# A change to a kernel

A Trainium2 kernel in Tile for eight cores. Each change is traced through the code before it is run; then its result is given, and at the end why.

## The inputs

From the reference program:

~~~python
kernel_name = 'mk_macaron_d1_jaxref_r8_b209a5'
~~~

The reference program's inputs, by name, type and shape, before any split over the cores:

~~~text
L0_attn_hidden_states: bfloat16 [4, 256, 256]
L0_attn_Wq: bfloat16 [256, 256]
L0_attn_Wk: bfloat16 [256, 256]
L0_attn_Wv: bfloat16 [256, 256]
L0_attn_Wo: bfloat16 [256, 256]
L0_attn_learnable_bias: bfloat16 [32, 128]
L0_attn_softmax_offset: bfloat16 [32]
L0_ffn_gate_w: bfloat16 [64, 256]
L0_ffn_w_gate: bfloat16 [64, 256, 176]
L0_ffn_w_up: bfloat16 [64, 256, 176]
L0_ffn_w_down: bfloat16 [64, 176, 256]
L0_ffn_sw_gate: bfloat16 [256, 352]
L0_ffn_sw_up: bfloat16 [256, 352]
L0_ffn_sw_down: bfloat16 [352, 256]
~~~

## The kernel

This version passes the check below. Parts that the changes do not touch are left out, as marked.

~~~python
import numpy as np
import ml_dtypes
import concourse.bass as bass
from concourse import mybir
BF = mybir.dt.bfloat16
F32 = mybir.dt.float32
FR = mybir.dt.float32r
# ... lines 8 to 13 stand in the diff
def input_shard_spec():
    return {
        "L0_ffn_w_gate": (ALL, None, None),
        "L0_ffn_w_up": (ALL, None, None),
# ... lines 18 to 22 left out
def _constants():
    bf = ml_dtypes.bfloat16
    t = np.arange(128)
    tri = (t[:, None] < t[None, :]).astype(np.float32) - BIG * np.eye(128, dtype=np.float32)
    ceo = np.broadcast_to((t[None, :] >= 64), (128, 128)).astype(np.float32)
    coe = np.broadcast_to((t[:, None] < 64), (128, 128)).astype(np.float32)
# ... lines 29 to 31 left out
    sel = np.zeros((64, 16, 128), np.float32)
# ... lines 33 to 35 left out
    sel = sel.reshape(64, 2048).astype(bf)
# ... lines 37 to 57 left out
    return cb, sel, cf, a2.reshape(8, 128, 2048).astype(bf), rope, tt.astype(bf)
def kernel(tc, ins, outs):
    nc = tc.nc
    groups = [list(range(8))]
    x_d, out = ins["L0_attn_hidden_states"], outs[0]
    cb_n, sel_n, cf_n, a2_n, rope_n, tt_n = _constants()
    cb_d, sel_d, cf_d = nc.inline_tensor(cb_n, "c_cb"), nc.inline_tensor(sel_n, "c_sel"), nc.inline_tensor(cf_n, "c_cf")
# ... lines 65 to 71 stand in the diff
            return pb.tile([128, 1024], F32, name="ps2")
        x_all = wp.tile([128, 8, 256], BF, name="x_all")
        xv = x_d.rearrange("b (q p) h -> p b q h", q=4)
        xt = x_all[:].rearrange("p (b two) h -> p b two h", two=2)
        gw = wp.tile([64, 256], BF, name="gw")
        cb = wp.tile([128, 898], BF, name="cb")
        cf = wp.tile([128, 149], F32, name="cf")
        nc.sync.dma_start(out=xt[0:64, :, 0, :], in_=xv[:, :, 0, :])
        nc.scalar.dma_start(out=gw[:], in_=ins["L0_ffn_gate_w"][:, :])
# ... lines 81 to 85 left out
        wz = wp.tile([128, 512], BF, name="wz")
        nc.vector.memset(wz[:], 0.0)
        def warm(n, rhs=None):
            t = ps2()
            rhs = wz[:] if rhs is None else rhs
            for i in range(n):
                nc.tensor.matmul(t[:, 0:rhs.free_size()], rhs[:, 0:128] if False else wz[:, 0:128], rhs, start=True, stop=True)
        warm(8)
        pid_s = nc.sync.snap(nc.sync.partition_id())
        pid_v = nc.vector.snap(nc.vector.partition_id())
        half_s = nc.sync.snap(pid_s % 2)
        oth_v = nc.vector.snap((pid_v // 2) * 2 + ((pid_v % 2) * -1 + 1))
# ... lines 98 to 113 stand in the diff
        nc.sync.dma_start(out=sel[:], in_=sel_d[:, :])
        swdb = wp.tile([88, 4, 256], BF, name="swdb")
        nc.sync.dma_start(out=swdb[:], in_=ins["L0_ffn_sw_down"].rearrange("(c p) i -> p c i", c=4))
# ... lines 117 to 131 stand in the diff
        nc.vector.tensor_scalar(out=gmean[:], in0=gsum[:], scalar1=1.0 / 256, scalar2=None, op0=OP.mult)
        gc = sp.tile([64, 256], F32, name="gc")
        nc.vector.tensor_scalar(out=gc[:], in0=gw[:], scalar1=gmean[:], scalar2=None, op0=OP.subtract)
        gch = sp.tile([64, 256], BF, name="gch")
        nc.vector.tensor_copy(out=gch[:], in_=gc[:])
        gcl = sp.tile([64, 256], BF, name="gcl")
        nc.vector.tensor_tensor(out=gcl[:], in0=gc[:], in1=gch[:], op=OP.subtract)
# ... lines 139 to 180 stand in the diff
        def layernorm(dst, src, tag):
            st = sp.tile([128, 6], F32, name="st" + tag)
            mv = sp.tile([128, 2], F32, name="mv" + tag)
            nc.vector.bn_stats(out=st[:], in_=src)
            nc.vector.bn_aggr(out=mv[:], in_=st[:])
# ... lines 186 to 192 stand in the diff
            pcv = pc[:, 0:64].rearrange("p (r e) -> p r e", r=8)
            pc4 = pc[:, 0:64].rearrange("p (b two e) -> p b two e", two=2, e=8)
            m4 = mown[:].rearrange("p (b two) e -> p b two e", two=2)
            mm = [(pcv, tri, mown[:]),
                  (pc4[:, :, 0, :], ceo, m4[:, :, 1, :]),
                  (pc4[:, :, 1, :], coe, m4[:, :, 0, :])]
            for s in range(1, 4):
                for h in range(2):
# ... lines 201 to 206 stand in the diff
            io = iota.rearrange("p (c e) -> p c e", e=8).unsqueeze(1)
            for q in range(4):
                D = sp.tile([128, 2, 32, 8], BF, name="D%s%d" % (tag, q), tag="D%d" % q)
                nc.vector.tensor_tensor(out=D[:], in0=pos[:, 2 * q:2 * q + 2, :].unsqueeze(2).broadcast_to([128, 2, 32, 8]),
# ... lines 211 to 246 stand in the diff
            for r in range(8):
# ... lines 248 to 253 stand in the diff
            nc.vector.tensor_copy(out=bTr[:, 0], in_=gxr[:, 0])
            nc.scalar.copy(out=bTr[:, 1], in_=gxr[:, 1])
            sl = None
            pl = ps()
            if first:
                psr = ps()
                for r in range(8):
# ... lines 261 to 266 stand in the diff
                sl = sp.tile([128, 2, 2], F32, name="sl")
                nc.vector.tensor_copy(out=sl[:], in_=ps4)
# ... lines 269 to 283 stand in the diff
                n = 0
                for hc in range(2):
                    for v in vs:
# ... lines 287 to 323 stand in the diff
            nc.vector.reduce_sum(wsl[:], pk[:], axis=AX.X)
            nc.vector.reciprocal(out=sm[:], in_=sm[:])
            nc.vector.tensor_tensor(out=wsl[:], in0=wsl[:], in1=sm[:], op=OP.mult)
            if first:
                nc.vector.tensor_tensor(out=wsl[:], in0=wsl[:], in1=hr[:, :, 1], op=OP.mult)
            ys = []
# ... lines 330 to 342 stand in the diff
                ys.append(y)
            return ys
        def gather(srcs, width, tag):
            alls = [sp.tile([128, 8, width], BF, name="all%s%d" % (tag, i)) for i in range(len(srcs))]
            with tc.collective(replica_groups=groups, shared_outs=[a[:] for a in alls], sems=len(srcs)) as cc:
                incs = []
                for a, s_, sem in zip(alls, srcs, cc.sems):
                    incs.append(cc.remote_dma_broadcast_einops(a[:], s_, remote_sem=sem, repeat="R p f -> S p R f"))
# ... lines 351 to 379 stand in the diff
                for c in range(4):
                    nc.tensor.matmul(pcs[i], hsT[:, c, 128 * i:128 * i + 128], swd_[:, c, :], start=(c == 0), stop=False)
            for k in range(nk):
                for i in range(nt):
                    for r in range(8):
# ... lines 385 to 443 stand in the diff
        h1 = half_s * 128
        for o, dst, delta in (
            (0, bt0[0:64, :, 0:64, :], 0), (1, bt0[64:128, :, 0:64, :], h1 - 64),
            (0, bt0[0:64, :, 64:128, :], h1 * -1 + 192), (1, bt0[64:128, :, 64:128, :], 128),
            (0, bt1[0:64], 0), (1, bt1[64:128], h1 * -1 + 64),
# ... lines 449 to 466 stand in the diff
        xn1 = sp.tile([128, 2, 256], F32, name="xn1")
        pt = ps()
        pt3 = pt[:].rearrange("p (c s) -> p c s", c=2)
# ... lines 470 to 472 left out
        for i in range(2):
            nc.vector.scalar_tensor_tensor(out=x1[:, i, :], in0=pcA[i][:, 0:256], scalar=0.25, in1=xo[:, i, :], op0=OP.mult, op1=OP.add)
            layernorm(xn1[:, i, :], x1[:, i, :], "t%d" % i)
            for hc in range(2):
                nc.tensor.transpose(pt3[:, hc, 128 * i:128 * i + 128], xn1[:, i, 128 * hc:128 * hc + 128], identf)
            src = pt3[:, :, 128 * i:128 * i + 128].rearrange("p c (b t) -> p c b t", b=2)
            for hc in range(2):
                dh = kv(x1h[:])[:, hc, :, i, ::-1]
                nc.scalar.copy(out=dh, in_=src[:, hc])
                nc.vector.tensor_tensor(out=kv(x1l[:])[:, hc, :, i, ::-1], in0=src[:, hc], in1=dh, op=OP.subtract)
        cs_k = rope[:].rearrange("p (v t) -> p v t", v=2)
        cs_q = rope[:].rearrange("p (v b o t) -> p v b o t", v=2, b=2, o=2)[:, :, :, 0, ::-1]
        qsb = sp.tile([128, 2, 2, 2, 64], F32, name="qsb", bufs=1)
        qr = sp.tile([128, 2, 2, 64], F32, name="qr")
# ... lines 487 to 493 stand in the diff
                n = 0
                for xh in (x1h, x1l):
                    for hc in range(2):
                        nc.tensor.matmul(pq4[:, v], W[:, hc, 128 * dc:128 * dc + 128], kv(xh[:])[:, hc, :, 0, ::-1], start=(n == 0), stop=(n == 3))
                        n += 1
            pk_ = ps()
            pk3 = pk_[:].rearrange("p (v t) -> p v t", v=2)
            for v, W in enumerate((wT[:, 1], wR[:, 1])):
                n = 0
                for xh in (x1h, x1l):
                    for hc in range(2):
                        nc.tensor.matmul(pk3[:, v, :], W[:, hc, 128 * dc:128 * dc + 128], xh[:, hc, :], start=(n == 0), stop=(n == 3))
                        n += 1
            nc.vector.tensor_tensor(out=qsb[:, dc], in0=pq4, in1=cs_q, op=OP.mult)
            nc.vector.tensor_tensor(out=qr[:, dc], in0=qsb[:, dc, 0], in1=qsb[:, dc, 1], op=OP.add)
            nc.vector.tensor_tensor(out=qe[:, dc], in0=qr[:, dc].rearrange("p b t -> p (b t)").unsqueeze(2).broadcast_to([128, 128, 4]),
# ... lines 510 to 515 stand in the diff
            n = 0
            for xh in (x1h, x1l):
                for hc in range(2):
                    nc.tensor.matmul(pv3[:, k, :], xh[:, hc, 128 * k:128 * k + 128], wT[:, 2, hc, :], start=(n == 0), stop=(n == 3))
# ... lines 520 to 550 stand in the diff
        pta3 = pta[:, 0:256].rearrange("p (c s) -> p c s", c=2)
        aoT = sp.tile([128, 2, 128], FR, name="aoT")
        pw2 = ps()
        for dc in range(2):
            hh = slice(16 * dc, 16 * dc + 16)
            nc.vector.tensor_tensor(out=den[:, hh], in0=po3[dc][:, :, 8], in1=eoff[:, hh], op=OP.add)
            nc.vector.reciprocal(out=den[:, hh], in_=den[:, hh])
            nc.scalar.copy(out=ao[:, hh, :], in_=po3[dc][:, :, 9:17])
            nc.vector.tensor_tensor(out=ao[:, hh, :], in0=po3[dc][:, :, 0:8], in1=ao[:, hh, :], op=OP.add)
            nc.vector.tensor_tensor(out=ao[:, hh, :], in0=ao[:, hh, :], in1=den[:, hh].unsqueeze(2).broadcast_to([128, 16, 8]), op=OP.mult)
            nc.tensor.transpose(pta3[:, dc, :], ao[:, hh, :].rearrange("p h d -> p (h d)"), identf)
            nc.scalar.copy(out=aoT[:, dc], in_=pta3[:, dc])
            nc.tensor.matmul(pw2[:, 0:256], aoT[:, dc, :], woT[:, dc, :], start=(dc == 0), stop=(dc == 1))
        x2 = sp.tile([128, 256], F32, name="x2")
        nc.vector.tensor_tensor(out=x2[:], in0=x1[:, 0, :], in1=pw2[:, 0:256], op=OP.add)
        pk2 = sp.tile([128, 320], BF, name="pk2")
# ... lines 567 to 587 stand in the diff
        nc.vector.scalar_tensor_tensor(out=x3[:], in0=pcB[:, 0:256], scalar=0.25, in1=x2[:], op0=OP.mult, op1=OP.add)
        (oa,) = gather([x3[:]], 256, "o")
        ov = out.rearrange("b (q p) h -> p b q h", q=4)
        ot = oa[:].rearrange("p (b two) h -> p b two h", two=2)
# ... lines 592 to 595 left out
~~~

## The check

Each version is built for the chip and then run in the instruction-level simulator with its race detector on. The run must end, and the outputs must be finite and agree with the reference within bounds. A version can fail by a data race, a semaphore race, a deadlock, NaN or inf, wrong values, a read of memory that it has not written, or a refusal by the build. The simulator fills memory that was never written with NaN and refuses most reads of bytes that still belong to an earlier tile. Tile gives a tile its slot at its first write; tiles of one tag take their slots in the order in which the code first writes them, while other ready work may be reordered; a deadlock over slots is found when the kernel is built.

## Change 1, to the kernel above

~~~diff
--- before.py
+++ after.py
@@ -8,6 +8,7 @@
 AF = mybir.ActivationFunctionType
 OP = mybir.AluOpType
 AX = mybir.AxisListType
+ET = mybir.EngineType
 BIG = 2048.0
 NEG = -30000.0
 ALL = ("core_a", "core_b", "hbm")
@@ -65,7 +66,8 @@
     a2_d, rope_d, tt_d = nc.inline_tensor(a2_n, "c_a2"), nc.inline_tensor(rope_n, "c_rope"), nc.inline_tensor(tt_n, "c_tt")
     tbl = nc.dram_tensor("bias_tbl", [8, 512, 4], BF)
     with tc.sbuf_pool(name="w", bufs=1) as wp, tc.sbuf_pool(name="s", bufs=1) as sp, \
-            tc.psum_pool(name="pa", bufs=4) as pa, tc.psum_pool(name="pb", bufs=2) as pb:
+            tc.psum_pool(name="pa", bufs=4) as pa, tc.psum_pool(name="pb", bufs=2) as pb, \
+            tc.manual_schedule(engines={ET.PE, ET.DVE, ET.Activation, ET.Pool}):
         def ps():
             return pa.tile([128, 512], F32, name="ps")
         def ps2():
@@ -98,16 +100,18 @@
         ident, tri, ones, ceo, coe = (cb[:, 128 * i:128 * i + 128] for i in range(5))
         iota, comb = cb[:, 640:896], cb[:4, 896:898]
         identf, cvec, mask4, maske = cf[:, 0:128], cf[:, 128:129], cf[:, 129:133], cf[:, 133:149]
-        wgu = wp.tile([128, 2, 8, 352], BF, name="wgu")
+        lb = wp.tile([32, 128], BF, name="lb")
+        nc.sync.dma_start(out=lb[:], in_=ins["L0_attn_learnable_bias"][:, :])
+        nc.sync.dma_start(out=tbl[:, :, :], in_=tt_d[:, :, :])
+        wgu = wp.tile([128, 2, 8, 2, 176], BF, name="wgu")
+        for j, nm in enumerate(("L0_ffn_w_gate", "L0_ffn_w_up")):
+            nc.sync.dma_start(out=wgu[:, j].rearrange("p e c i -> p e (c i)"), in_=ins[nm].rearrange("e (p c) i -> p e (c i)", c=2))
         wd = wp.tile([88, 2, 8, 256], BF, name="wd")
-        for nm, o in (("L0_ffn_w_gate", 0), ("L0_ffn_w_up", 176)):
-            for hc in range(2):
-                nc.sync.dma_start(out=wgu[:, hc, :, o:o + 176], in_=ins[nm].rearrange("e (c p) i -> c p e i", c=2)[hc])
-        swb = wp.tile([128, 2, 704], BF, name="swb")
-        nc.sync.dma_start(out=swb[:, :, 0:352], in_=ins["L0_ffn_sw_gate"].rearrange("(c p) i -> p c i", c=2))
-        nc.sync.dma_start(out=swb[:, :, 352:704], in_=ins["L0_ffn_sw_up"].rearrange("(c p) i -> p c i", c=2))
         for ic in range(2):
             nc.sync.dma_start(out=wd[:, ic], in_=ins["L0_ffn_w_down"].rearrange("e (c p) h -> c p e h", c=2)[ic])
+        swb = wp.tile([128, 2, 2, 352], BF, name="swb")
+        nc.sync.dma_start(out=swb[:, 0], in_=ins["L0_ffn_sw_gate"].rearrange("(p c) i -> p c i", c=2))
+        nc.sync.dma_start(out=swb[:, 1], in_=ins["L0_ffn_sw_up"].rearrange("(p c) i -> p c i", c=2))
         a2 = wp.tile([128, 8, 256], BF, name="a2")
         nc.sync.dma_start(out=a2[:], in_=a2_d[bass.ds(pid_s, 1), :, :].rearrange("a p (r c) -> p (a r) c", r=8))
         sel = wp.tile([64, 2048], BF, name="sel")
@@ -117,15 +121,24 @@
         wqkvo = wp.tile([128, 4, 2, 256], BF, name="wqkvo")
         for i, nm in enumerate(("Wq", "Wk", "Wv", "Wo")):
             nc.sync.dma_start(out=wqkvo[:, i], in_=ins["L0_attn_" + nm].rearrange("(c p) i -> p c i", c=2))
-        lb = wp.tile([32, 128], BF, name="lb")
-        nc.sync.dma_start(out=lb[:], in_=ins["L0_attn_learnable_bias"][:, :])
-        nc.sync.dma_start(out=tbl[:, :, :], in_=tt_d[:, :, :])
         rope = wp.tile([128, 512], F32, name="rope")
         nc.sync.dma_start(out=rope[:], in_=rope_d[bass.ds(pid_s, 1), :, :].rearrange("a p c -> p (a c)"))
         offb = wp.tile([128, 32], BF, name="offb")
         nc.sync.dma_start(out=offb[:], in_=ins["L0_attn_softmax_offset"][None, :].broadcast_to([128, 32]))
         mhalf = wp.tile([128, 8], F32, name="mhalf")
         nc.gpsimd.memset(mhalf[:], -0.5)
+        bigt = wp.tile([128, 1], F32, name="bigt")
+        nc.gpsimd.memset(bigt[:], BIG)
+        pfs, pls = [], []
+        for j in range(3):
+            pf = wp.tile([128, 1024], F32, name="pf%d" % j)
+            pl_ = wp.tile([128, 1024], BF, name="pl%d" % j)
+            nc.gpsimd.memset(pf[:, 0:256], 0.0)
+            nc.gpsimd.memset(pl_[:, 0:256], 0.0)
+            pfs.append(pf)
+            pls.append(pl_)
+        va = wp.tile([128, 2, 32, 18], BF, name="va")
+        nc.gpsimd.memset(va[:, :, :, 8:9], 1.0)
         gsum = sp.tile([64, 1], F32, name="gsum")
         nc.vector.reduce_sum(gsum[:], gw[:], axis=AX.X)
         gmean = sp.tile([64, 1], F32, name="gmean")
@@ -139,42 +152,58 @@
         pg = pa.tile([128, 2, 3, 64], BF, name="ps")
         for hc in range(2):
             for j, src in enumerate((gch, gcl, gw)):
-                nc.tensor.transpose(pg[:, hc, j, :], src[:, 128 * hc:128 * hc + 128], ident[:64, :64])
+                nc.tensor.transpose(pg[:, hc, j, :], src[:, hc::2], ident[:64, :64])
         gwT = wp.tile([128, 2, 3, 64], BF, name="gwT")
         nc.vector.tensor_copy(out=gwT[:], in_=pg[:])
         gwTf = wp.tile([128, 2, 64], F32, name="gwTf")
         maskA = sp.tile([128, 8, 64], BF, name="maskA")
         top8 = sp.tile([128, 8, 8], F32, name="top8")
-        mvx = sp.tile([128, 8, 2], F32, name="mvx")
-        plog = ps()
-        plog3 = plog[:].rearrange("p (r e) -> p r e", r=8)
+        mvx = sp.tile([128, 4, 2], F32, name="mvx")
+        sx = sp.tile([128, 4], F32, name="sx")
+        vx = sp.tile([128, 4], F32, name="vx")
+        sv = sp.tile([128, 8, 2], F32, name="sv")
         xT = sp.tile([128, 2, 4, 2, 128], BF, name="xT")
-        def xstat(r):
+        sve = sv[:].rearrange("p (b two) v -> p two b v", two=2)
+        def xstat(b):
             st = sp.tile([128, 6], F32, name="stx", bufs=2)
-            nc.vector.bn_stats(out=st[:], in_=x_all[:, r, :])
-            nc.vector.bn_aggr(out=mvx[:, r, :], in_=st[:])
+            nc.vector.bn_stats(out=st[:], in_=x_all[:, 2 * b, :])
+            nc.vector.bn_aggr(out=mvx[:, b, :], in_=st[:])
         order = [[0, 2, 4, 6], [1, 3, 5, 7]]
         for q in range(2):
             pt = pa.tile([128, 4, 2, 128], BF, name="ps")
             for j, r in enumerate(order[q]):
                 for hc in range(2):
-                    nc.tensor.transpose(pt[:, j, hc, :], x_all[:, r, 128 * hc:128 * hc + 128], ident)
+                    nc.tensor.transpose(pt[:, j, hc, :], x_all[:, r, hc::2], ident)
             nc.scalar.copy(out=xT[:, q, 0:2], in_=pt[:, 0:2])
             nc.vector.tensor_copy(out=xT[:, q, 2:4], in_=pt[:, 2:4])
+        plb = pa.tile([128, 32], BF, name="ps")
+        nc.tensor.transpose(plb[:], lb[:], ident[:32, :32])
+        lbT = sp.tile([128, 32], BF, name="lbT")
+        nc.scalar.copy(out=lbT[:], in_=plb[:])
+        xstat(0)
+        plogs = [ps(), ps()]
+        plog3 = [p[:, 0:256].rearrange("p (r e) -> p r e", r=4) for p in plogs]
         for q in range(2):
-            plog = ps()
-            plog3 = plog[:, 0:256].rearrange("p (r e) -> p r e", r=4)
             for j, r in enumerate(order[q]):
                 n = 0
                 for hc in range(2):
                     for v in range(2):
-                        nc.tensor.matmul(plog3[:, j, :], xT[:, q, j, hc, :], gwT[:, hc, v, :], start=(n == 0), stop=(n == 3))
+                        nc.tensor.matmul(plog3[q][:, j, :], xT[:, q, j, hc, :], gwT[:, hc, v, :], start=(n == 0), stop=(n == 3))
                         n += 1
+        warm(7, xT[:, 1, 2:4].rearrange("p a b c -> p (a b c)"))
+        scr = sp.tile([128, 256], F32, name="scr", bufs=2)
+        for b in range(4):
+            nc.scalar.activation(out=scr[:], in_=x_all[:, 2 * b + 1, :], func=AF.Copy, accum_out=sx[:, b:b + 1])
+        nc.gpsimd.tensor_scalar(out=sve[:, 1, :, 0], in0=sx[:], scalar1=-1.0 / 256, scalar2=None, op0=OP.mult)
+        for b in range(4):
+            nc.scalar.activation(out=scr[:], in_=x_all[:, 2 * b + 1, :], func=AF.Square, bias=sv[:, 2 * b + 1, 0:1], accum_out=vx[:, b:b + 1])
+        nc.gpsimd.tensor_scalar(out=sve[:, 1, :, 1], in0=vx[:], scalar1=1.0 / 256, scalar2=1e-5, op0=OP.mult, op1=OP.add)
+        nc.gpsimd.tensor_tensor(out=sve[:, 1, :, 1], in0=sve[:, 1, :, 1], in1=mhalf[:, 0:4], op=OP.pow)
+        for q in range(2):
             for j, r in enumerate(order[q]):
-                nc.vector.max(out=top8[:, r, :], in_=plog3[:, j, :])
+                nc.vector.max(out=top8[:, r, :], in_=plog3[q][:, j, :])
             v2 = lambda t: t.rearrange("p (b two) e -> p b two e", two=2)[:, :, q, :]
-            nc.vector.tensor_tensor(out=v2(maskA[:]), in0=plog3, in1=v2(top8[:])[:, :, 5:6].broadcast_to([128, 4, 64]), op=OP.is_ge)
-        warm(6, xT[:, 1, 2:4].rearrange("p a b c -> p (a b c)"))
+            nc.vector.tensor_tensor(out=v2(maskA[:]), in0=plog3[q], in1=v2(top8[:])[:, :, 5:6].broadcast_to([128, 4, 64]), op=OP.is_ge)
         def rstd_into(dst, var, n):
             nc.gpsimd.tensor_scalar(out=dst, in0=var, scalar1=1e-5, scalar2=None, op0=OP.add)
             nc.gpsimd.tensor_tensor(out=dst, in0=dst, in1=mhalf[:, 0:n], op=OP.pow)
@@ -186,7 +215,7 @@
             rs = sp.tile([128, 1], F32, name="rs" + tag)
             rstd_into(rs[:], mv[:, 1:2], 1)
             nc.vector.tensor_scalar(out=dst, in0=src, scalar1=mv[:, 0:1], scalar2=rs[:], op0=OP.subtract, op1=OP.mult)
-        def dispatch(mask, tag):
+        def dispatch(mask, tag, fill=None):
             mown = sp.tile([128, 8, 8], BF, name="mown" + tag)
             nc.vector.tensor_copy(out=mown[:], in_=mask[:, :, bass.ds(pid_v * 8, 8)])
             pc = ps()
@@ -201,6 +230,8 @@
                     mm.append((pc4[:, s:4, :, :], ones, m4[:, 0:4 - s, h:h + 1, :].broadcast_to([128, 4 - s, 2, 8])))
             for i, (o, l, r) in enumerate(mm):
                 nc.tensor.matmul(o, l, r, start=(i == 0), stop=(i == len(mm) - 1), skip_group_check=True)
+            if fill is not None:
+                fill()
             pos = sp.tile([128, 8, 8], BF, name="pos" + tag)
             nc.vector.tensor_scalar(out=pos[:], in0=pcv, scalar1=BIG, scalar2=None, op0=OP.add)
             Ds = []
@@ -211,36 +242,38 @@
                                         in1=io.broadcast_to([128, 2, 32, 8]), op=OP.is_equal)
                 Ds.append(D)
             return Ds
-        def combine_onehot(mask, nt, tag):
+        def onehot_pos(mask, nt, tag):
             pc = ps()
             n = 128 * nt
             for r in range(8):
                 nc.tensor.matmul(pc[:64, 0:n], mask[:, r, :], a2[:, r, 0:n], start=(r == 0), stop=(r == 7))
             posT = sp.tile([64, 256], BF, name="posT" + tag, tag="posT")
-            nc.vector.tensor_scalar(out=posT[:, 0:n], in0=pc[:64, 0:n], scalar1=BIG, scalar2=None, op0=OP.add)
+            nc.scalar.activation(out=posT[:, 0:n], in_=pc[:64, 0:n], func=AF.Identity, bias=bigt[:64])
             OT = sp.tile([128, 16, n], BF, name="OT" + tag, tag="OT")
+            return posT, OT
+        def onehot_part(posT, OT, nt, j_, on_act):
+            n = 128 * nt
             per = 512 // n
-            for j_, s in enumerate(range(0, 16, per)):
-                po = ps()
-                for j in range(per):
-                    nc.tensor.matmul(po[:, j * n:j * n + n], sel[:, 128 * (s + j):128 * (s + j) + 128], posT[:, 0:n], start=True, stop=True)
-                src = po[:]
-                if j_ % 2 == 0:
-                    rp = sp.tile([128, 512], BF, name="rp", bufs=2)
-                    nc.scalar.copy(out=rp[:], in_=po[:])
-                    src = rp[:]
-                nc.vector.tensor_scalar(out=OT[:, s:s + per, :], in0=src.rearrange("p (a b) -> p a b", a=per), scalar1=cvec, scalar2=None, op0=OP.is_equal)
-            return OT
+            s = j_ * per
+            po = ps()
+            for j in range(per):
+                nc.tensor.matmul(po[:, j * n:j * n + n], sel[:, 128 * (s + j):128 * (s + j) + 128], posT[:, 0:n], start=True, stop=True)
+            src = po[:]
+            if on_act:
+                rp = sp.tile([128, 512], BF, name="rp", bufs=2)
+                nc.scalar.copy(out=rp[:], in_=po[:])
+                src = rp[:]
+            nc.vector.tensor_scalar(out=OT[:, s:s + per, :], in0=src.rearrange("p (a b) -> p a b", a=per), scalar1=cvec, scalar2=None, op0=OP.is_equal)
         cs = wp.tile([128, 2, 352], F32, name="cs")
         def colsums():
             for k in range(2):
                 pcs = ps()
                 for hc in range(2):
                     for e4 in range(4):
-                        nc.tensor.matmul(pcs[32 * e4:32 * e4 + 32, 0:352], ones[:, 0:32], wgu[:, hc, 4 * k + e4, :],
+                        nc.tensor.matmul(pcs[32 * e4:32 * e4 + 32, 0:352], ones[:, 0:32], wgu[:, :, 4 * k + e4, hc, :],
                                          start=(hc == 0), stop=(hc == 1), tile_position=(0, 32 * e4))
                 nc.scalar.copy(out=cs[:, k, :], in_=pcs[:, 0:352])
-        def experts(Ds, xsrc, stat, tag):
+        def experts(Ds, xsrc, stat, tag, fills):
             first = stat is not None
             gx = ps()
             gx3 = gx[:].rearrange("p (c s) -> p c s", c=2)
@@ -248,6 +281,7 @@
                 for hc in range(2):
                     nc.tensor.matmul(gx3[:, hc, :], xsrc(r, hc), Ds[r // 2][:, r % 2].rearrange("p c e -> p (c e)"),
                                      start=(r == 0 and hc == 0), stop=(r == 7), skip_group_check=True)
+            fills[0]()
             bT = sp.tile([128, 2, 256], BF, name="bT" + tag)
             gxr = gx3.rearrange("p h (c e) -> p h e c", e=8)
             bTr = bT[:].rearrange("p h (e c) -> p h e c", e=8)
@@ -261,6 +295,7 @@
                     nc.tensor.matmul(psr[:4, 0:256], stat[:, r, :], Ds[r // 2][:, r % 2].rearrange("p c e -> p (c e)"), start=(r == 0), stop=(r == 7))
                 slr = sp.tile([4, 256], BF, name="slr")
                 nc.scalar.copy(out=slr[:].rearrange("p (e c) -> p e c", e=8), in_=psr[:4, 0:256].rearrange("p (c e) -> p e c", e=8))
+                colsums()
                 ps4 = pl[:, 128:132].rearrange("p (k v) -> p k v", k=2)
                 for k in range(2):
                     nc.tensor.matmul(ps4[:, k, :], slr[:, 128 * k:128 * k + 128], comb, start=True, stop=True)
@@ -269,15 +304,15 @@
                 hr = sp.tile([128, 2, 2], F32, name="hr")
                 nc.vector.tensor_scalar(out=hr[:, :, 0], in0=sl[:, :, 1], scalar1=0.5, scalar2=None, op0=OP.mult)
                 nc.vector.tensor_tensor(out=hr[:, :, 1], in0=sl[:, :, 1], in1=sl[:, :, 1], op=OP.mult)
-            pgu = []
+            pgb = ps2()
+            pgu = [pgb[:, 0:352], pgb[:, 512:864]]
             for k in range(2):
-                pgk = ps()
-                pgu.append(pgk)
                 for hc in range(2):
                     for e4 in range(4):
                         e = 4 * k + e4
-                        nc.tensor.matmul(pgk[32 * e4:32 * e4 + 32, 0:352], bT[:, hc, 32 * e:32 * e + 32], wgu[:, hc, e, :],
+                        nc.tensor.matmul(pgu[k][32 * e4:32 * e4 + 32, :], bT[:, hc, 32 * e:32 * e + 32], wgu[:, :, e, hc, :],
                                          start=(hc == 0), stop=(hc == 1), tile_position=(0, 32 * e4))
+            fills[1]()
             pl3 = pl[:, 0:128].rearrange("p (k e) -> p k e", k=2)
             vs = (0, 1) if first else (2,)
             for k in range(2):
@@ -287,37 +322,52 @@
                         nc.tensor.matmul(pl3[:, k, :], bT[:, hc, 128 * k:128 * k + 128], gwT[:, hc, v, :], start=(n == 0), stop=(n == 2 * len(vs) - 1), skip_group_check=True)
                         n += 1
             hdt = F32 if first else BF
-            ph = pa.tile([128, 2, 2, 128], hdt, name="ps")
-            hT = [sp.tile([88, 2, 2, 128], BF, name="hTh" + tag)]
-            if first:
-                hT.append(sp.tile([88, 2, 2, 128], BF, name="hTl"))
+            hTs = []
+            th = [sp.tile([128, 176], F32, name="th%s%d" % (tag, k), tag="th%d" % k) for k in range(2)]
+            hid = [sp.tile([128, 176], hdt, name="hid%s%d" % (tag, k)) for k in range(2)]
+            gu = []
             for k in range(2):
-                th = sp.tile([128, 176], F32, name="th" + tag, bufs=2)
-                hid = sp.tile([128, 176], hdt, name="hid" + tag, bufs=2)
                 if first:
-                    tgu = sp.tile([128, 352], F32, name="tgu", bufs=2)
-                    for a_ in (0, 176):
-                        nc.vector.scalar_tensor_tensor(out=tgu[:, a_:a_ + 176], in0=cs[:, k, a_:a_ + 176], scalar=sl[:, k, 0:1], in1=pgu[k][:, a_:a_ + 176], op0=OP.mult, op1=OP.add)
-                    g_, u_ = tgu[:, 0:176], tgu[:, 176:352]
-                    nc.scalar.activation(out=th[:], in_=g_, func=AF.Tanh, scale=hr[:, k, 0:1])
+                    tgu = sp.tile([128, 352], F32, name="tgu%d" % k)
+                    gu.append((tgu[:, 0:176], tgu[:, 176:352]))
                 else:
-                    g_, u_ = pgu[k][:, 0:176], pgu[k][:, 176:352]
-                    nc.scalar.activation(out=th[:], in_=g_, func=AF.Tanh, scale=0.5)
-                nc.vector.scalar_tensor_tensor(out=th[:], in0=th[:], scalar=1.0, in1=g_, op0=OP.add, op1=OP.mult)
-                nc.vector.tensor_tensor(out=hid[:], in0=th[:], in1=u_, op=OP.mult)
+                    gu.append((pgu[k][:, 0:176], pgu[k][:, 176:352]))
+            def fix(k, j):
+                if first:
+                    nc.vector.scalar_tensor_tensor(out=gu[k][j], in0=cs[:, k, 176 * j:176 * j + 176], scalar=sl[:, k, 0:1], in1=pgu[k][:, 176 * j:176 * j + 176], op0=OP.mult, op1=OP.add)
+            def hidden(k):
+                nc.vector.scalar_tensor_tensor(out=th[k][:], in0=th[k][:], scalar=1.0, in1=gu[k][0], op0=OP.add, op1=OP.mult)
+                nc.vector.tensor_tensor(out=hid[k][:], in0=th[k][:], in1=gu[k][1], op=OP.mult)
+            def turn(k):
+                ph = pa.tile([128, 2, 128], hdt, name="ps")
                 for ic in range(2):
-                    nc.tensor.transpose(ph[:88, k, ic, :], hid[:, 88 * ic:88 * ic + 88], identf if first else ident)
-                nc.scalar.copy(out=hT[0][:, k], in_=ph[:88, k])
+                    nc.tensor.transpose(ph[:88, ic, :], hid[k][:, 88 * ic:88 * ic + 88], identf if first else ident)
+                hT = [sp.tile([88, 2, 128], BF, name="hTh%s%d" % (tag, k))]
+                nc.scalar.copy(out=hT[0][:], in_=ph[:88])
                 if first:
-                    nc.vector.tensor_tensor(out=hT[1][:, k], in0=ph[:88, k], in1=hT[0][:, k], op=OP.subtract)
+                    hT.append(sp.tile([88, 2, 128], BF, name="hTl%d" % k))
+                    nc.vector.tensor_tensor(out=hT[1][:], in0=ph[:88], in1=hT[0][:], op=OP.subtract)
+                hTs.append(hT)
+            fix(0, 0)
+            fix(1, 0)
+            for k in range(2):
+                nc.scalar.activation(out=th[k][:], in_=gu[k][0], func=AF.Tanh, scale=hr[:, k, 0:1] if first else 0.5)
+            fix(0, 1)
+            hidden(0)
+            fix(1, 1)
+            hidden(1)
+            turn(0)
             mx = sp.tile([128, 2], F32, name="mx" + tag)
             nc.vector.tensor_reduce(out=mx[:], in_=pl3, axis=AX.X, op=OP.max, negate=True)
             if first:
                 nc.vector.tensor_tensor(out=mx[:], in0=mx[:], in1=sl[:, :, 1], op=OP.mult)
+            fills[2]()
+            turn(1)
             ex = sp.tile([128, 2, 64], F32, name="ex" + tag)
             sm = sp.tile([128, 2], F32, name="sm" + tag)
             for k in range(2):
                 nc.scalar.activation(out=ex[:, k, :], in_=pl3[:, k, :], func=AF.Exp, bias=mx[:, k:k + 1], scale=sl[:, k, 1:2] if first else 1.0, accum_out=sm[:, k:k + 1])
+            fills[3]()
             pk = sp.tile([128, 2, 8], F32, name="pk" + tag)
             nc.vector.tensor_tensor(out=pk[:], in0=ex[:, :, bass.ds(pid_v * 8, 8)], in1=maske.rearrange("p (k e) -> p k e", k=2), op=OP.mult)
             wsl = sp.tile([128, 2], F32, name="wsl" + tag)
@@ -330,13 +380,13 @@
             for k in range(2):
                 py = ps()
                 n = 0
-                for b in hT:
+                for b in hTs[k]:
                     for ic in range(2):
                         for e4 in range(4):
-                            nc.tensor.matmul(py[32 * e4:32 * e4 + 32, 0:256], b[:, k, ic, 32 * e4:32 * e4 + 32], wd[:, ic, 4 * k + e4, :],
-                                             start=(n == 0), stop=(n == 2 * len(hT) - 1), tile_position=(0, 32 * e4))
+                            nc.tensor.matmul(py[32 * e4:32 * e4 + 32, 0:256], b[:, ic, 32 * e4:32 * e4 + 32], wd[:, ic, 4 * k + e4, :],
+                                             start=(n == 0), stop=(n == 2 * len(hTs[k]) - 1), tile_position=(0, 32 * e4))
                         n += 1
-                y = sp.tile([128, 512 if first else 256], BF, name="y%s%d" % (tag, k))
+                y = sp.tile([128, 512 if first else 256], BF, name="yo%s%d" % (tag, k))
                 nc.scalar.activation(out=y[:, 0:256], in_=py[:, 0:256], func=AF.Copy, scale=wsl[:, k:k + 1])
                 if first:
                     nc.vector.scalar_tensor_tensor(out=y[:, 256:512], in0=py[:, 0:256], scalar=wsl[:, k:k + 1], in1=y[:, 0:256], op0=OP.mult, op1=OP.subtract)
@@ -351,29 +401,18 @@
                 for a, sem, inc in zip(alls, cc.sems, incs):
                     cc.wait_inc(sem, inc, acquire=[a[:]])
             return alls
-        def transpose_tokens(src, dt, tag):
-            pt = ps()
-            pt3 = pt[:, 0:256].rearrange("p (c s) -> p c s", c=2)
-            for hc in range(2):
-                nc.tensor.transpose(pt3[:, hc, :], src[:, 128 * hc:128 * hc + 128], identf)
-            o = sp.tile([128, 2, 128], dt, name="tT" + tag)
-            nc.scalar.copy(out=o[:], in_=pt3)
-            return o
-        def shared(xTs, n, dt, tag):
-            hs = sp.tile([88, 4, n], dt, name="hs" + tag, tag="hs")
-            for c in range(4):
-                pg_ = ps()
-                for j in range(2):
-                    i = 0
-                    for xT_ in xTs:
-                        for hc in range(2):
-                            nc.tensor.matmul(pg_[:88, j * n:j * n + n], swb[:, hc, 352 * j + 88 * c:352 * j + 88 * c + 88], xT_[:, hc, :], start=(i == 0), stop=(i == 2 * len(xTs) - 1))
-                            i += 1
-                th = sp.tile([88, 256], F32, name="sth", bufs=2)
-                nc.scalar.activation(out=th[:, 0:n], in_=pg_[:88, 0:n], func=AF.Tanh, scale=0.5)
-                nc.vector.scalar_tensor_tensor(out=th[:, 0:n], in0=th[:, 0:n], scalar=1.0, in1=pg_[:88, 0:n], op0=OP.add, op1=OP.mult)
-                nc.vector.tensor_tensor(out=hs[:, c, :], in0=th[:, 0:n], in1=pg_[:88, n:2 * n], op=OP.mult)
-            return hs
+        def shared_part(hs, xTs, n, c):
+            pg_ = ps()
+            for j in range(2):
+                i = 0
+                for xT_ in xTs:
+                    for hc in range(2):
+                        nc.tensor.matmul(pg_[:88, j * n:j * n + n], swb[:, j, hc, 88 * c:88 * c + 88], xT_[:, hc, :], start=(i == 0), stop=(i == 2 * len(xTs) - 1))
+                        i += 1
+            th = sp.tile([88, 256], F32, name="sth", bufs=2)
+            nc.scalar.activation(out=th[:, 0:n], in_=pg_[:88, 0:n], func=AF.Tanh, scale=0.5)
+            nc.vector.scalar_tensor_tensor(out=th[:, 0:n], in0=th[:, 0:n], scalar=1.0, in1=pg_[:88, 0:n], op0=OP.add, op1=OP.mult)
+            nc.vector.tensor_tensor(out=hs[:, c, :], in0=th[:, 0:n], in1=pg_[:88, n:2 * n], op=OP.mult)
         def combine(pcs, OTt, chunks, hsT, swd_, nt, nh):
             nk = len(chunks)
             for i in range(nt):
@@ -385,59 +424,68 @@
                         for v in range(nh):
                             nc.tensor.matmul(pcs[i], OTt[:, 2 * r + k, 128 * i:128 * i + 128], chunks[k][:, r, 256 * v:256 * v + 256],
                                              start=False, stop=(k == nk - 1 and r == 7 and v == nh - 1))
-        Da = dispatch(maskA[:], "a")
-        for r in range(8):
-            xstat(r)
-        sv = sp.tile([128, 8, 2], F32, name="sv")
-        nc.gpsimd.tensor_scalar(out=sv[:, :, 0], in0=mvx[:, :, 0], scalar1=-1.0, scalar2=None, op0=OP.mult)
-        rstd_into(sv[:, :, 1], mvx[:, :, 1], 8)
+        ya_t = [sp.tile([128, 8, 512], BF, name="ya%d" % k) for k in range(2)]
+        Da = dispatch(maskA[:], "a", lambda: xstat(1))
+        xstat(2)
+        xstat(3)
+        nc.gpsimd.tensor_scalar(out=sve[:, 0, :, 0], in0=mvx[:, :, 0], scalar1=-1.0, scalar2=None, op0=OP.mult)
+        rstd_into(sve[:, 0, :, 1], mvx[:, :, 1], 4)
         stat = sp.tile([128, 8, 4], BF, name="stat")
         nc.gpsimd.tensor_copy(out=stat[:, :, 0:2], in_=sv[:])
         nc.gpsimd.tensor_tensor(out=stat[:, :, 2:4], in0=sv[:], in1=stat[:, :, 0:2], op=OP.subtract)
+        nc.gpsimd.tensor_copy(out=gwTf[:], in_=gwT[:, :, 2, :])
         xo = sp.tile([128, 2, 256], BF, name="xo")
-        nc.vector.tensor_copy(out=xo[:, 0:1, :], in_=x_all[:, bass.ds(pid_v, 1), :])
-        nc.vector.tensor_copy(out=xo[:, 1:2, :], in_=x_all[:, bass.ds(oth_v, 1), :])
         so = sp.tile([128, 2, 2], F32, name="so")
-        nc.vector.tensor_copy(out=so[:, 0:1, :], in_=sv[:, bass.ds(pid_v, 1), :])
-        nc.vector.tensor_copy(out=so[:, 1:2, :], in_=sv[:, bass.ds(oth_v, 1), :])
         xn = sp.tile([128, 2, 256], F32, name="xn")
-        pxn = ps()
-        pxn3 = pxn[:].rearrange("p (c s) -> p c s", c=2)
-        for i in range(2):
-            nc.vector.tensor_scalar(out=xn[:, i, :], in0=xo[:, i, :], scalar1=so[:, i, 0:1], scalar2=so[:, i, 1:2], op0=OP.add, op1=OP.mult)
-            for hc in range(2):
-                nc.tensor.transpose(pxn3[:, hc, 128 * i:128 * i + 128], xn[:, i, 128 * hc:128 * hc + 128], identf)
         xnh = sp.tile([128, 2, 256], BF, name="xnh")
         xnl = sp.tile([128, 2, 256], BF, name="xnl")
-        nc.scalar.copy(out=xnh[:], in_=pxn3)
-        nc.vector.tensor_tensor(out=xnl[:], in0=pxn3, in1=xnh[:], op=OP.subtract)
-        hs = shared([xnh, xnl], 256, FR, "a")
-        colsums()
-        y = experts(Da, lambda r, hc: x_all[:, r, 128 * hc:128 * hc + 128], stat[:], "a")
-        ya = gather([t[:] for t in y], 512, "ya")
-        OT = combine_onehot(maskA[:], 2, "a")
-        swdr = wp.tile([88, 4, 256], FR, name="swdr")
-        nc.gpsimd.tensor_copy(out=swdr[:], in_=swdb[:])
-        nc.gpsimd.tensor_copy(out=gwTf[:], in_=gwT[:, :, 2, :])
-        wT = wp.tile([128, 3, 2, 256], BF, name="wT")
-        woT = wp.tile([128, 2, 256], FR, name="woT")
-        wR = wp.tile([128, 2, 2, 256], BF, name="wR")
-        for i in range(4):
-            pw = pa.tile([128, 2, 2, 128], BF, name="ps")
-            for ic in range(2):
-                for oc in range(2):
-                    nc.tensor.transpose(pw[:, ic, oc, :], wqkvo[:, i, oc, 128 * ic:128 * ic + 128], ident)
-            pwv = pw[:].rearrange("p a b c -> p a (b c)")
-            nc.scalar.copy(out=wT[:, i] if i < 3 else woT[:], in_=pwv)
-            if i < 2:
-                pr = wT[:, i].rearrange("p a (h two d) -> p a h two d", two=2, d=4)
-                wr = wR[:, i].rearrange("p a (h two d) -> p a h two d", two=2, d=4)
-                nc.gpsimd.tensor_scalar(out=wr[:, :, :, 0, :], in0=pr[:, :, :, 1, :], scalar1=-1.0, scalar2=None, op0=OP.mult)
-                nc.gpsimd.tensor_copy(out=wr[:, :, :, 1, :], in_=pr[:, :, :, 0, :])
-        plb = pa.tile([128, 32], BF, name="ps")
-        nc.tensor.transpose(plb[:], lb[:], ident[:32, :32])
-        lbT = sp.tile([128, 32], BF, name="lbT")
-        nc.scalar.copy(out=lbT[:], in_=plb[:])
+        hs = sp.tile([88, 4, 256], FR, name="hsa", tag="hs")
+        def own_tokens():
+            for i, who in enumerate((pid_v, oth_v)):
+                nc.vector.tensor_copy(out=xo[:, i:i + 1, :], in_=x_all[:, bass.ds(who, 1), :])
+                nc.vector.tensor_copy(out=so[:, i:i + 1, :], in_=sv[:, bass.ds(who, 1), :])
+        def xn_turn():
+            for i in range(2):
+                nc.vector.tensor_scalar(out=xn[:, i, :], in0=xo[:, i, :], scalar1=so[:, i, 0:1], scalar2=so[:, i, 1:2], op0=OP.add, op1=OP.mult)
+            pxn = ps()
+            pxn3 = pxn[:].rearrange("p (c s) -> p c s", c=2)
+            for i in range(2):
+                for hc in range(2):
+                    nc.tensor.transpose(pxn3[:, hc, 128 * i:128 * i + 128], xn[:, i, hc::2], identf)
+            nc.scalar.copy(out=xnh[:], in_=pxn3)
+            nc.vector.tensor_tensor(out=xnl[:], in0=pxn3, in1=xnh[:], op=OP.subtract)
+        sa = [xnh, xnl]
+        y = experts(Da, lambda r, hc: x_all[:, r, hc::2], stat[:], "a",
+                    [lambda: None, lambda: (own_tokens(), xn_turn()), lambda: shared_part(hs, sa, 256, 0), lambda: shared_part(hs, sa, 256, 1)])
+        with tc.collective(replica_groups=groups, shared_outs=[a[:] for a in ya_t], sems=2) as cc:
+            yi = [cc.remote_dma_broadcast_einops(a[:], s_[:], remote_sem=sem, repeat="R p f -> S p R f") for a, s_, sem in zip(ya_t, y, cc.sems)]
+            for c in (2, 3):
+                shared_part(hs, sa, 256, c)
+            posT, OT = onehot_pos(maskA[:], 2, "a")
+            swdr = wp.tile([88, 4, 256], FR, name="swdr")
+            nc.gpsimd.tensor_copy(out=swdr[:], in_=swdb[:])
+            for j_ in range(8):
+                onehot_part(posT, OT, 2, j_, j_ % 2 == 0)
+            wT = wp.tile([128, 3, 2, 256], BF, name="wT")
+            woT = wp.tile([128, 2, 256], FR, name="woT")
+            wR = wp.tile([128, 2, 2, 256], BF, name="wR")
+            for i in range(4):
+                pw = pa.tile([128, 2, 2, 128], BF, name="ps")
+                for ic in range(2):
+                    for oc in range(2):
+                        nc.tensor.transpose(pw[:, ic, oc, :], wqkvo[:, i, oc, 128 * ic:128 * ic + 128], ident)
+                pwv = pw[:].rearrange("p a b c -> p a (b c)")
+                nc.scalar.copy(out=wT[:, i] if i < 3 else woT[:], in_=pwv)
+                if i < 2:
+                    pr = wT[:, i].rearrange("p a (h two d) -> p a h two d", two=2, d=4)
+                    wr = wR[:, i].rearrange("p a (h two d) -> p a h two d", two=2, d=4)
+                    nc.gpsimd.tensor_scalar(out=wr[:, :, :, 0, :], in0=pr[:, :, :, 1, :], scalar1=-1.0, scalar2=None, op0=OP.mult)
+                    nc.gpsimd.tensor_copy(out=wr[:, :, :, 1, :], in_=pr[:, :, :, 0, :])
+            eoff = wp.tile([128, 32], F32, name="eoff")
+            nc.scalar.activation(out=eoff[:], in_=offb[:], func=AF.Exp)
+            for a, sem, inc in zip(ya_t, cc.sems, yi):
+                cc.wait_inc(sem, inc, acquire=[a[:]])
+        ya = ya_t
         nc.sync.dma_start(out=tbl[:, 256:384, :].rearrange("g d m -> d g m"), in_=lbT[:].rearrange("d (g m) -> d g m", m=4))
         bt0 = wp.tile([128, 8, 128, 4], BF, name="bt0")
         bt1 = wp.tile([128, 8, 64, 4], BF, name="bt1")
@@ -449,18 +497,6 @@
         ):
             src = bass.AP(tensor=tbl, offset=(delta + 193) * 4, ap=[[4, 64], [2048, 8], [1, 256]])
             nc.sync.dma_start(out=dst.rearrange("p g i m -> p g (i m)"), in_=src)
-        eoff = wp.tile([128, 32], F32, name="eoff")
-        nc.scalar.activation(out=eoff[:], in_=offb[:], func=AF.Exp)
-        pfs, pls = [], []
-        for j in range(3):
-            pf = wp.tile([128, 1024], F32, name="pf%d" % j)
-            pl_ = wp.tile([128, 1024], BF, name="pl%d" % j)
-            nc.gpsimd.memset(pf[:, 0:256], 0.0)
-            nc.gpsimd.memset(pl_[:, 0:256], 0.0)
-            pfs.append(pf)
-            pls.append(pl_)
-        va = wp.tile([128, 2, 32, 18], BF, name="va")
-        nc.gpsimd.memset(va[:, :, :, 8:9], 1.0)
         pcA = [ps(), ps()]
         combine([p[:, 0:256] for p in pcA], OT, ya, hs, swdr, 2, 2)
         x1 = sp.tile([128, 2, 256], F32, name="x1")
@@ -487,7 +523,7 @@
         qe = sp.tile([128, 2, 128, 4], FR, name="qe")
         ksb = sp.tile([128, 2, 256], F32, name="ksb")
         kT = sp.tile([128, 2, 256], FR, name="kT")
-        for dc in range(2):
+        def proj(dc):
             pq = ps()
             pq4 = pq[:, 0:256].rearrange("p (v b t) -> p v b t", v=2, b=2)
             for v, W in enumerate((wT[:, 0], wR[:, 0])):
@@ -510,6 +546,38 @@
                                     in1=mask4.unsqueeze(1).broadcast_to([128, 128, 4]), op=OP.mult)
             nc.vector.tensor_tensor(out=ksb[:], in0=pk3, in1=cs_k, op=OP.mult)
             nc.vector.tensor_tensor(out=kT[:, dc, :], in0=ksb[:, 0, :], in1=ksb[:, 1, :], op=OP.add)
+        ss = {}
+        def bias(u):
+            ss[u] = s = ps2()
+            nc.tensor.matmul(s[:, 512:1024], ident, bt0[:, u].rearrange("p i m -> p (i m)"), start=True, stop=False)
+            nc.tensor.matmul(s[:, 256:512], ident, bt1[:, u].rearrange("p i m -> p (i m)"), start=True, stop=False)
+        def scores(u):
+            s, dc, g = ss[u], u // 4, u % 4
+            rows = slice(32 * g, 32 * g + 32)
+            qf = qe[rows, dc].rearrange("p i m -> p (i m)")
+            nc.tensor.matmul(s[:, 512:1024], kT[rows, dc, 0:128], qf, start=False, stop=True, tile_position=(32 * g, 0))
+            nc.tensor.matmul(s[:, 256:512], kT[rows, dc, 128:256], qf[:, 256:512], start=False, stop=True, tile_position=(32 * g, 0))
+            pf, pl_ = pfs[u % 3], pls[u % 3]
+            nc.scalar.activation(out=pf[:, 256:1024], in_=s[:, 256:1024], func=AF.Exp)
+        def split(u):
+            pf, pl_ = pfs[u % 3], pls[u % 3]
+            hi = pf[:].bitcast(BF).rearrange("p (c two) -> p c two", two=2)[:, :, 1]
+            nc.vector.tensor_tensor(out=pl_[:, 256:1024], in0=pf[:, 256:1024], in1=hi[:, 256:1024], op=OP.subtract)
+        def values(u):
+            dc, g = u // 4, u % 4
+            pf, pl_ = pfs[u % 3], pls[u % 3]
+            hi = pf[:].bitcast(BF).rearrange("p (c two) -> p c two", two=2)[:, :, 1]
+            hi4 = hi.rearrange("p (k i m) -> p k i m", k=2, m=4)
+            lo4 = pl_[:].rearrange("p (k i m) -> p k i m", k=2, m=4)
+            for m in range(4):
+                h = u * 4 + m
+                o = po3[dc][:, 4 * g + m, :]
+                for k in range(2):
+                    nc.tensor.matmul(o[:, 0:17], hi4[:, 1 - k, :, m], va[:, k, h, 0:17], start=(g + m + k == 0), stop=False, skip_group_check=True)
+                    nc.tensor.matmul(o[:, 0:9], lo4[:, 1 - k, :, m], va[:, k, h, 0:9], start=False, stop=(g == 3 and m == 3 and k == 1), skip_group_check=True)
+        proj(0)
+        bias(0)
+        bias(1)
         pv = ps()
         pv3 = pv[:].rearrange("p (k d) -> p k d", k=2)
         for k in range(2):
@@ -520,31 +588,21 @@
                     n += 1
         pv4 = pv3.rearrange("p k (h d) -> p k h d", d=8)
         nc.scalar.copy(out=va[:, :, :, 0:8], in_=pv4)
+        scores(0)
         nc.vector.tensor_tensor(out=va[:, :, :, 9:17], in0=pv4, in1=va[:, :, :, 0:8], op=OP.subtract)
+        scores(1)
+        split(0)
         pos_ = [ps(), ps()]
         po3 = [p[:, 0:288].rearrange("p (h c) -> p h c", c=18) for p in pos_]
         for u in range(8):
-            dc, g = u // 4, u % 4
-            gg = 4 * dc + g
-            s = ps2()
-            rows = slice(32 * g, 32 * g + 32)
-            qf = qe[rows, dc].rearrange("p i m -> p (i m)")
-            nc.tensor.matmul(s[:, 512:1024], ident, bt0[:, gg].rearrange("p i m -> p (i m)"), start=True, stop=False)
-            nc.tensor.matmul(s[:, 256:512], ident, bt1[:, gg].rearrange("p i m -> p (i m)"), start=True, stop=False)
-            nc.tensor.matmul(s[:, 512:1024], kT[rows, dc, 0:128], qf, start=False, stop=True, tile_position=(32 * g, 0))
-            nc.tensor.matmul(s[:, 256:512], kT[rows, dc, 128:256], qf[:, 256:512], start=False, stop=True, tile_position=(32 * g, 0))
-            pf, pl_ = pfs[u % 3], pls[u % 3]
-            nc.scalar.activation(out=pf[:, 256:1024], in_=s[:, 256:1024], func=AF.Exp)
-            hi = pf[:].bitcast(BF).rearrange("p (c two) -> p c two", two=2)[:, :, 1]
-            nc.vector.tensor_tensor(out=pl_[:, 256:1024], in0=pf[:, 256:1024], in1=hi[:, 256:1024], op=OP.subtract)
-            hi4 = hi.rearrange("p (k i m) -> p k i m", k=2, m=4)
-            lo4 = pl_[:].rearrange("p (k i m) -> p k i m", k=2, m=4)
-            for m in range(4):
-                h = gg * 4 + m
-                o = po3[dc][:, 4 * g + m, :]
-                for k in range(2):
-                    nc.tensor.matmul(o[:, 0:17], hi4[:, 1 - k, :, m], va[:, k, h, 0:17], start=(g + m + k == 0), stop=False, skip_group_check=True)
-                    nc.tensor.matmul(o[:, 0:9], lo4[:, 1 - k, :, m], va[:, k, h, 0:9], start=False, stop=(g == 3 and m == 3 and k == 1), skip_group_check=True)
+            if u + 2 < 8:
+                bias(u + 2)
+                scores(u + 2)
+            if u == 0:
+                proj(1)
+            if u + 1 < 8:
+                split(u + 1)
+            values(u)
         den = sp.tile([128, 32], F32, name="den")
         ao = sp.tile([128, 32, 8], F32, name="ao")
         pta = ps()
@@ -567,21 +625,34 @@
         xn2 = sp.tile([128, 256], F32, name="xn2")
         layernorm(xn2[:], x2[:], "u")
         nc.gpsimd.tensor_copy(out=pk2[:, 0:256], in_=xn2[:])
-        x2T = transpose_tokens(xn2, F32, "u")
+        ptu = ps()
+        ptu3 = ptu[:, 0:256].rearrange("p (c s) -> p c s", c=2)
+        for hc in range(2):
+            nc.tensor.transpose(ptu3[:, hc, :], xn2[:, hc::2], identf)
+        x2T = sp.tile([128, 2, 128], F32, name="x2T")
+        nc.scalar.copy(out=x2T[:], in_=ptu3)
         pl2 = ps()
         for hc in range(2):
             nc.tensor.matmul(pl2[:, 0:64], x2T[:, hc, :], gwTf[:, hc, :], start=(hc == 0), stop=(hc == 1))
         t8 = sp.tile([128, 8], F32, name="t8")
         nc.vector.max(out=t8[:], in_=pl2[:, 0:64])
         nc.vector.tensor_scalar(out=pk2[:, 256:320], in0=pl2[:, 0:64], scalar1=t8[:, 5:6], scalar2=None, op0=OP.is_ge)
-        (xa,) = gather([pk2[:]], 320, "x2")
         x2Tb = sp.tile([128, 2, 128], BF, name="x2Tb")
         nc.scalar.copy(out=x2Tb[:], in_=x2T[:])
-        hs2 = shared([x2Tb], 128, BF, "b")
-        Db = dispatch(xa[:, :, 256:320], "b")
-        y2 = experts(Db, lambda r, hc: xa[:, r, 128 * hc:128 * hc + 128], None, "b")
+        hs2 = sp.tile([88, 4, 128], BF, name="hs2")
+        for c in range(4):
+            shared_part(hs2, [x2Tb], 128, c)
+        warm(10, x2Tb[:].rearrange("p a b -> p (a b)"))
+        (xa,) = gather([pk2[:]], 320, "x2")
+        maskB = xa[:, :, 256:320]
+        hold = {}
+        Db = dispatch(maskB, "b", lambda: hold.update(o=onehot_pos(maskB, 1, "b")))
+        posT2, OT2 = hold["o"]
+        y2 = experts(Db, lambda r, hc: xa[:, r, hc:256:2], None, "b",
+                     [lambda: None, lambda: onehot_part(posT2, OT2, 1, 0, True), lambda: onehot_part(posT2, OT2, 1, 1, True), lambda: onehot_part(posT2, OT2, 1, 2, False)])
+        onehot_part(posT2, OT2, 1, 3, False)
+        warm(6, y2[1][:])
         yb = gather([t[:] for t in y2], 256, "yb")
-        OT2 = combine_onehot(xa[:, :, 256:320], 1, "b")
         pcB = ps()
         combine([pcB[:, 0:256]], OT2, yb, hs2, swdb, 1, 1)
         x3 = sp.tile([128, 256], BF, name="x3")
~~~

### Trace

1. Hunks in order.
- Engine enum; `tc.manual_schedule` over PE, DVE, Activation and Pool. Pools `pa` (4 slots) and `pb` (2 slots) stay.
- Weight loads: `wgu` becomes [128,2,8,2,176], `swb` [128,2,2,352]; `lb` and `tbl` loads move up.
- `bigt` is new; the memsets of `pf`, `pl_`, `va` move up.
- Gate and x transposes read `hc::2`; odd rows get statistics on ScalarE through `scr`, `sx`, `vx`.
- `dispatch` takes a fill; `combine_onehot` splits into `onehot_pos` and `onehot_part`.
- `experts` takes four fills, puts `pgu` in one `ps2` tile, splits `ph` and `hT` per k, renames y to `yo`.
- `shared` becomes `shared_part`; own-token work becomes closures; the first gather is opened around other work.
- Attention is pipelined through `bias`, `scores`, `split`, `values`, `proj`.
- The second feed-forward uses the same pieces, with more `warm` calls.

2. Is the H permutation applied everywhere? `"e (p c) i -> p e (c i)"` puts row 2p+c at partition p, half c. Activations use `x_all[:, r, hc::2]`, `xn[:, i, hc::2]`, `xn2[:, hc::2]`, `xa[:, r, hc:256:2]`, and the gate uses `src[:, hc::2]`. For hc=1, p=5 all give row 11. `swb` uses `"(p c) i -> p c i"`, and `x2Tb` is a copy of `x2T`, so it agrees. `wqkvo` keeps `(c p)` and its consumer `xn1` keeps `128 * hc` slices. The upper bound in `hc:256:2` keeps the mask columns 256 to 319 out. Both conventions are closed.

3. Gate/up columns: `wgu[:, :, e, hc, :]` walks j then i, 2×176 = 352 elements, so gate is 0:176 and up 176:352. `cs` from `colsums` has the same order, and `fix(k, j)` slices `176 * j`. The operand is 3-D while the output is [32,352]; free sizes agree at 352, within one bank. Partition steps come from dim 0 only. Whether the builder also wants equal ranks the Trainium skill does not say; a small doubt remains.

4. PSUM space: `pa` is 4×1 bank, `pb` 2×2 banks, 8 in all. `pgb[:, 0:352]` lies in the first bank and `pgb[:, 512:864]` begins exactly at the second, so neither matmul crosses a bank.

5. Can fixed order starve a `pa` slot?
- Prologue: `pg`, two `pt`, `plb` are each followed by their evacuation; then `plogs` takes two, read by the mask before `dispatch`.
- `dispatch`: `pc`; for "b" the fill adds a second `pc`, read at once. Two live.
- `experts` "a": `gx` is evacuated to `bT`; `psr` is read into `slr`; `colsums` takes one at a time; `pl` is first written at `ps4`. Then `pxn` beside `pl`, then `ph`, `pg_`, `ph`. Each has its reader right after it, so at most three are live.
- Attention: `pos_` tiles are first written in `values`. At u=0 `proj(1)` takes two slots before that write. At u=4 `po3[1]` joins `po3[0]`.
- Tail: `po3[0]`, `po3[1]`, `pta`, `pw2` make at most four, with `pv` and projections done. No fifth is needed before a release.

6. `pb`: `bias(0)` and `bias(1)` fill both slots. At u=0 `bias(2)` needs the slot of `ss[0]`, whose last access is the Exp in `scores(0)`, earlier in every queue. At u=5, `bias(7)` needs the slot of 5, whose Exp came in `scores(5)` at u=3. The `warm` tiles have no reader and free after their matmuls. No cycle.

7. `pfs[u % 3]` reuse: `scores(u + 2)` at u=1 writes set 0; `values(0)` read it one trip earlier. At u=4 it writes set 0 for 6, after `values(3)`. `split(u + 1)` precedes `values(u + 1)` in all trips, and `split(0)` is before the loop. Unit 4 is scored at u=2 and needs `qe[:, 1]`, `kT[:, 1]`; `proj(1)` ran at u=0. Columns 0:256 stay zero from the early memsets, as every later write begins at 256.

8. Accumulation: `bias` uses `start=True` and `scores` `start=False` later. Does something between clear the bits? The other matmuls go to other slots, hence other banks; `bias(1)` is another two-bank tile. In `pl`, `ps4` is computed and read into `sl`, then pl3's starts clear the bank's bits; the ordering k=0 complete, then k=1, adds nothing after a clear. The Trainium skill's PSUM page says the clear touches bits and not data, so k=0's logits survive.

9. Statistics: `sx` sums row 2b+1, Pool writes minus the mean to `sve[:, 1, :, 0]`, which is sv[:, 2b+1, 0], the bias of the Square. `vx`/256 + 1e-5 to the power -0.5 fills column 1. Even rows come from `mvx[:, b]`, `xstat(0)` to `xstat(3)`: all four calls exist (before the logits, as the fill, then two). All eight rows of `sv` are written before `stat` and `own_tokens`. The accumulator outputs are fp32, and `sm` already used the same output without a memset.

10. `onehot_pos`: ScalarE Identity with `bias=bigt[:64]` equals adding BIG; the values feed the same bf16 tile. For nt=2, per=2, j_ 0..7 covers s=0..14; for nt=1, per=4, j_ 0..3 covers 0..12. Each of 16 rows of `OT` is written. The fourth part of "b" follows `experts` and precedes `combine`.

11. `hidden` in "b" reads `gu` from PSUM with `th` in SBUF: a single PSUM tensor per VectorE instruction. `fix` has `cs` in SBUF and `pgu` in PSUM, also one. The Pool operands `sx`, `vx`, `sve`, `mvx`, `gwT` are all SBUF. `hr` is referenced only under `first`.

12. Names: y as `"y%s%d"` would have met the new `ya0`; the rename to `yo` separates them. Shared tags `th0`, `D0`, `posT`, `OT`: the "a" readers all precede the "b" writes. Space growth is chiefly `scr` at 2 KiB, offset by fewer th and hid copies.

13. Collective: the broadcasts start before the work, and that work touches neither `ya_t` nor writes `y`. `cc.wait_inc(sem, inc, acquire=[a[:]])` precedes `combine`, the first reader of `ya`. Each tile has its own semaphore. The body's PE, ScalarE and DVE work does not depend on a peer, so no cross-core wait cycle forms. `tbl`: the full write, the `lbT` write, then the reads keep code order.

14. Weighing: no certain fault was met. The riskiest new access is `ya_t` filled by peers while local work runs, closed by the `wait_inc` with `acquire` before `combine`. Remaining doubt lies in manual order around a collective and the 3-D matmul operand. The forecast is a pass.

Verdict before the run: it passes the check (chance of passing: 80 in 100).

### Result

The version passed the check.

## Why change 1 passed

A near version deadlocked:

~~~text
concourse.bass_interp.DeadlockException: Deadlock detected!
Tile ya0_300 (needed by I-554, InstRemoteDMABroadcastHostgenTriggerAnt from kernel.py::460) is waiting for a slot of tag 'ya0' (without tag= or offset=, a tile's tag is its name) of pool 's' (bufs=1); all of that tag's slots are held by ya0_530.
Tile ya1_301 (needed by I-554, InstRemoteDMABroadcastHostgenTriggerAnt from kernel.py::460) is waiting for a slot of tag 'ya1' (without tag= or offset=, a tile's tag is its name) of pool 's' (bufs=1); all of that tag's slots are held by ya1_550.
If the tiles on a line above must be live at the same time, raise bufs= for their tag or give some of them another tag.
[cut]
~~~

From that version to this one:

~~~diff
--- before.py
+++ after.py
@@ -387,5 +387,5 @@
                                              start=(n == 0), stop=(n == 2 * len(hTs[k]) - 1), tile_position=(0, 32 * e4))
                         n += 1
-                y = sp.tile([128, 512 if first else 256], BF, name="y%s%d" % (tag, k))
+                y = sp.tile([128, 512 if first else 256], BF, name="yo%s%d" % (tag, k))
                 nc.scalar.activation(out=y[:, 0:256], in_=py[:, 0:256], func=AF.Copy, scale=wsl[:, k:k + 1])
                 if first:
~~~

Two tiles must be alive together at the first broadcast: the source `y[k]`, and the receive tile made by `ya_t = [sp.tile([128, 8, 512], BF, name="ya%d" % k) for k in range(2)]`. Both come from pool `s`, with `bufs=1`. With no `tag=`, the name is the tag.

The near version named the source `"y%s%d" % (tag, k)`. With tag "a" that gives `ya0` and `ya1`, the receive tiles' own names. A slot goes to a tile at its first write. So the later-created `ya0_530`, written by `nc.scalar.activation(out=y[:, 0:256], ...)`, took it, although `ya0_300` was created earlier. I-554, from the line that opens the collective, is the first write of `ya0_300`, and the broadcasts that read the source come behind it, so the source cannot be released before I-554 runs, and I-554 cannot run before the release. The message names exactly these pairs, for `ya0` and `ya1`.

Here `name="yo%s%d"` gives `yoa0` and `yoa1`, separate tags. The rule comes from the message ("a tile's tag is its name") and the slot rule stated with the check.

The kernel before the change used the same `"y%s%d"` name safely, because `gather` named its receive tiles `"all%s%d"`. The near version gave no program, so nothing of it reaches a chip; this version on a chip is not run.

The trace in hindsight. The forecast was right. Step 12 decided it: it saw that `"y%s%d"` would meet the new `ya0` and that the rename separates them, though it did not say why the clash would be fatal.

One false detail there: "offset by fewer th and hid copies". The `hid` count is unchanged: `hida` and `hidb` had two buffers each, now `hida0`, `hida1`, `hidb0`, `hidb1`. Only th shrank, from four copies of 704 bytes to two.

Step 14 ranked the `ya_t` arrival highest; the near run shows the slot clash at the same collective was the closer danger. The pass settles, for the checker, step 3's doubt about the 3-D matmul operand and the doubt about manual order around the collective.

To carry over. When a change replaces a helper's tiles with new named ones, spell out every formatted tile name in that pool: a collective's source and destination that share a default tag with `bufs=1` deadlock at the build.
